# A change to a kernel

A Trainium2 kernel in Tile. Each change is traced through the code before it is run; then its result is given, and at the end why.

## The inputs

From the reference program:

~~~python
kernel_name = 'mk_adj_resnorm_d2_adj_512_0dd8aa'
def setup_inputs(seed: int = 0):
    np.random.seed(seed)
    _w = jnp.asarray
    def _rec_inputs():
        import jax
        import jax.numpy as jnp
        _gk = jax.random.key(seed)
        x = -0.0005207 + 1.001 * jax.random.normal(jax.random.fold_in(_gk, 1), (4096, 512), jnp.float32)
        _a = jax.random.bernoulli(jax.random.fold_in(_gk, 2), 0.00390625, (4096, 4096))
        _a = jnp.logical_or(_a, jnp.swapaxes(_a, -1, -2))
        _a = jnp.logical_or(_a, jnp.eye(4096, dtype=bool))
        _af = _a.astype(jnp.float32)
        adj = _af
        return x, adj
    x, adj = _rec_inputs()
    def _L0_gnn_setup():
        import jax, jax.numpy as jnp
        import numpy as np
        N, F, FH, H = (4096, 512, 64, 8)
        ALPHA = 0.2
        key = jax.random.key(seed)
        ks = jax.random.split(key, 6)
        X = jax.random.normal(ks[0], (N, F), dtype=jnp.float32)
        A = (jax.random.uniform(ks[1], (N, N)) < 0.02).astype(jnp.float32)
        glorot_w = (2.0 / (F + FH)) ** 0.5
        glorot_a = (2.0 / (FH + 1)) ** 0.5
        W = jax.random.normal(ks[2], (H, F, FH), dtype=jnp.float32) * glorot_w
        a_self = jax.random.normal(ks[3], (H, FH), dtype=jnp.float32) * glorot_a
        a_neigh = jax.random.normal(ks[4], (H, FH), dtype=jnp.float32) * glorot_a
        b = jnp.zeros((H, FH), dtype=jnp.float32)
        return {'X': X, 'A': A, 'W': W, 'a_self': a_self, 'a_neigh': a_neigh, 'b': b}
    _L0_gnn_all = _L0_gnn_setup()
    _L0_gnn_in = {k: v for k, v in _L0_gnn_all.items() if k in ('W', 'a_self', 'a_neigh', 'b', )}
    del _L0_gnn_all
    def _L1_gnn_setup():
        import jax, jax.numpy as jnp
        import numpy as np
        N = 4096
        DIM_IN = 512
        DIM_Q = 512
        DIM_K = 512
        N_GRAPHS = 32
        key = jax.random.key(seed)
        ks = jax.random.split(key, 9)
        x = jax.random.normal(ks[0], (N, DIM_IN), dtype=jnp.float32)
        b = jax.random.normal(ks[1], (N, N), dtype=jnp.float32)
        edge_encoding = jax.random.normal(ks[2], (N, N), dtype=jnp.float32)
        ptr = jnp.arange(N_GRAPHS + 1, dtype=jnp.int64) * (N // N_GRAPHS)
        s_in = 1.0 / np.sqrt(DIM_IN)
        Wq = jax.random.normal(ks[3], (DIM_Q, DIM_IN), dtype=jnp.float32) * s_in
        bq = jnp.zeros((DIM_Q,), dtype=jnp.float32)
        Wk = jax.random.normal(ks[4], (DIM_K, DIM_IN), dtype=jnp.float32) * s_in
        bk = jnp.zeros((DIM_K,), dtype=jnp.float32)
        Wv = jax.random.normal(ks[5], (DIM_K, DIM_IN), dtype=jnp.float32) * s_in
        bv = jnp.zeros((DIM_K,), dtype=jnp.float32)
        return {'x': x, 'b': b, 'edge_encoding': edge_encoding, 'ptr': ptr, 'Wq': Wq, 'bq': bq, 'Wk': Wk, 'bk': bk, 'Wv': Wv, 'bv': bv}
    _L1_gnn_all = _L1_gnn_setup()
    _L1_gnn_in = {k: v for k, v in _L1_gnn_all.items() if k in ('ptr', 'Wq', 'bq', 'Wk', 'bk', 'Wv', 'bv', )}
    del _L1_gnn_all
    return {
        "x": x,
        "adj": adj,
        "L0_gnn_W": _L0_gnn_in["W"],
        "L0_gnn_a_self": _L0_gnn_in["a_self"],
        "L0_gnn_a_neigh": _L0_gnn_in["a_neigh"],
        "L0_gnn_b": _L0_gnn_in["b"],
        "L1_gnn_ptr": _L1_gnn_in["ptr"],
        "L1_gnn_Wq": _L1_gnn_in["Wq"],
        "L1_gnn_bq": _L1_gnn_in["bq"],
        "L1_gnn_Wk": _L1_gnn_in["Wk"],
        "L1_gnn_bk": _L1_gnn_in["bk"],
        "L1_gnn_Wv": _L1_gnn_in["Wv"],
        "L1_gnn_bv": _L1_gnn_in["bv"],
    }
~~~

## The kernel

This version passes the check below. Parts that the changes do not touch are left out, as marked.

~~~python
import math
from contextlib import ExitStack
import concourse.bass as bass
import concourse.tile as tile
from concourse import mybir
from concourse.bass import ts
from concourse.masks import make_identity
from concourse._compat import with_exitstack
F32 = mybir.dt.float32
BF16 = mybir.dt.bfloat16
I32 = mybir.dt.int32
AF = mybir.ActivationFunctionType
OP = mybir.AluOpType
AX = mybir.AxisListType
PSUM = bass.MemoryType.PSUM
DRAM = bass.MemoryType.DRAM
P = 128
ALPHA = 0.2
EPS = 1e-5
OFF_MASK = -1000000.0
LOWEST = -3.4e38
def row_bcast(v, n):
    return bass.AP(tensor=v.tensor, offset=v.offset, ap=[[0, P], [1, n]])
# ... lines 24 to 41 left out
):
    nc = tc.nc
    N, F = x.shape
    H, _, FH = W.shape
    NT = N // P
    FC = F // P
    NPTR = ptr.shape[0]
    G = 4
    GF = G * FH
    NG = H // G
    HALF = N // 2
    scale = 1.0 / float(F) ** 0.5
    const = ctx.enter_context(tc.tile_pool(name="const", bufs=1))
    small = ctx.enter_context(tc.tile_pool(name="small", bufs=4))
    dram = ctx.enter_context(tc.tile_pool(name="dram", bufs=1, space=DRAM))
    h_d = dram.tile([N, GF * (NG - 1)], F32, name="h_d")
    x1_d = dram.tile([N, F], F32, name="x1_d")
    qT_d = dram.tile([F, N], F32, name="qT_d")
    ident = const.tile([P, P], F32, name="ident")
    make_identity(nc, ident)
    neg_half = const.tile([P, 1], F32, name="neg_half")
    nc.gpsimd.memset(neg_half, -0.5)
    def layernorm(dst, src):
        stats = small.tile([P, 6], F32, name="stats")
        nc.vector.bn_stats(stats, src)
        mv = small.tile([P, 2], F32, name="mv")
        nc.vector.bn_aggr(mv, stats)
        ve = small.tile([P, 1], F32, name="ve")
        nc.gpsimd.tensor_scalar_add(ve, mv[:, 1:2], EPS)
        rstd = small.tile([P, 1], F32, name="rstd")
        nc.gpsimd.tensor_tensor(rstd, ve, neg_half, OP.pow)
        nc.vector.tensor_scalar(dst, src, mv[:, 0:1], rstd, op0=OP.subtract, op1=OP.mult)
    def evacuate(i, dst, src):
        if i % 4 == 3:
            nc.vector.tensor_copy(dst, src)
        else:
            nc.scalar.copy(dst, src)
    gcol = const.tile([P, NT], F32, name="gcol")
    with tc.tile_pool(name="ids", bufs=1) as ids:
        p_i = ids.tile([P, NPTR], I32, name="p_i")
        nc.sync.dma_start(p_i, row_bcast(ptr, NPTR))
        p_f = ids.tile([P, NPTR], F32, name="p_f")
        nc.vector.tensor_copy(p_f, p_i)
        n_i = ids.tile([P, NT], I32, name="n_i")
        nc.gpsimd.iota(n_i, pattern=[[P, NT]], base=0, channel_multiplier=1)
        n_f = ids.tile([P, NT], F32, name="n_f")
# ... lines 88 to 93 left out
    with tc.tile_pool(name="head", bufs=1) as head, tc.tile_pool(
        name="xin", bufs=2
    ) as xin, tc.tile_pool(name="arow", bufs=3) as arow, tc.tile_pool(
        name="work", bufs=3
    ) as work, tc.tile_pool(name="pt", bufs=3) as ptp, tc.tile_pool(
        name="ps_t", bufs=3, space=PSUM
    ) as ps_t, tc.tile_pool(name="ps_o", bufs=2, space=PSUM) as ps_o:
        for g in range(NG):
            h0 = g * G
            w_sb = head.tile([P, FC, G, FH], F32, name="w_sb")
# ... lines 104 to 108 left out
            for name, v in (("as_b", a_self), ("an_b", a_neigh), ("b_b", b)):
                vecs[name] = head.tile([P, G, FH], F32, name=name)
# ... lines 111 to 114 left out
            feats = head.tile([P, NT, G, FH], F32, name="feats")
            s_col = head.tile([P, NT, G], F32, name="s_col")
            s_col2 = head.tile([P, NT, G], F32, name="s_col2")
            t_row = head.tile([P, G, N], F32, name="t_row")
            for j in range(NT):
                xt = xin.tile([P, F], F32, name="xt")
                nc.sync.dma_start(xt, x[ts(j, P), :])
                pt = ps_t.tile([P, FC, P], F32, name="ps_tr")
                for c in range(FC):
                    nc.tensor.transpose(pt[:, c, :], xt[:, ts(c, P)], ident)
                xT = xin.tile([P, FC, P], F32, name="xT")
                nc.scalar.copy(xT, pt)
                pf = ps_o.tile([P, GF], F32, name="ps_acc")
# ... lines 128 to 136 left out
                prod = xin.tile([P, G, FH], F32, name="prod")
                nc.vector.tensor_mul(prod, feats[:, j], vecs["as_b"])
                nc.vector.tensor_reduce(s_col[:, j, :], prod, AX.X, OP.add)
                prod = xin.tile([P, G, FH], F32, name="prod")
                nc.vector.tensor_mul(prod, feats[:, j], vecs["an_b"])
                t_col = small.tile([P, G], F32, name="t_col")
                nc.vector.tensor_reduce(t_col, prod, AX.X, OP.add)
                pb = ps_t.tile([P, G, P], F32, name="ps_tr")
# ... lines 145 to 150 left out
            for i in range(NT):
                a_half = []
                for q in range(2):
                    a_q = arow.tile([P, HALF], F32, name="a_q")
# ... lines 155 to 157 left out
                if g == NG - 1:
                    xt = xin.tile([P, F], F32, name="xt")
                    nc.sync.dma_start(xt, x[ts(i, P), :])
                    hp = xin.tile([P, GF * (NG - 1)], F32, name="hp")
                    nc.sync.dma_start(hp, h_d[ts(i, P), :])
                sums = small.tile([P, G], F32, name="sums")
                acc = ps_o.tile([P, G, FH], F32, name="ps_acc")
                for h in range(G):
                    d = work.tile([P, N], F32, name="d")
                    mx = small.tile([P, 2], F32, name="mx")
# ... lines 168 to 179 left out
                    nm = small.tile([P, 1], F32, name="nm")
# ... lines 181 to 184 left out
                    for k in range(NT // 8):
                        pt = ps_t.tile([P, 8, P], F32, name="ps_tr")
                        for u in range(8):
                            nc.tensor.transpose(pt[:, u, :], d[:, ts(8 * k + u, P)], ident)
                        pT = ptp.tile([P, 8, P], F32, name="pT")
# ... lines 190 to 199 left out
                rs = small.tile([P, G], F32, name="rs")
                nc.vector.reciprocal(rs, sums)
                o = xin.tile([P, G, FH], F32, name="o")
# ... lines 203 to 217 left out
    keep = ctx.enter_context(tc.tile_pool(name="keep", bufs=1))
    kT = keep.tile([P, FC, N], F32, name="kT")
    v_sb = keep.tile([P, NT, F], F32, name="v_sb")
    grow = keep.tile([P, N], BF16, name="grow")
    with tc.tile_pool(name="wts", bufs=1) as wts, tc.tile_pool(
        name="prep", bufs=3
    ) as prep, tc.tile_pool(name="x1T", bufs=2) as x1Tp, tc.tile_pool(
        name="ps_p", bufs=3, space=PSUM
    ) as ps_p, tc.tile_pool(name="ps_m", bufs=4, space=PSUM) as ps_m:
        wT = {}
        for name, w in (("k", Wk), ("v", Wv), ("q", Wq)):
            wT[name] = wts.tile([P, FC, F], F32, name="wT_" + name)
            for c in range(FC):
                wn = prep.tile([P, F], F32, name="xn")
                nc.sync.dma_start(wn, w[ts(c, P), :])
                pw = ps_p.tile([P, FC, P], F32, name="ps_tr")
# ... lines 234 to 236 left out
        bk_c = wts.tile([P, FC], F32, name="bk_c")
        bq_c = wts.tile([P, FC], F32, name="bq_c")
# ... lines 239 to 241 left out
        bv_b = wts.tile([P, F], F32, name="bv_b")
        nc.sync.dma_start(bv_b, row_bcast(bv, F))
        for k in range(NT // 4):
            pg = ps_p.tile([P, 4, P], F32, name="ps_tr")
# ... lines 246 to 251 left out
        for blk in range(NT // 4):
            x1T = x1Tp.tile([P, FC, 4, P], F32, name="x1T")
            for u in range(4):
                xn = prep.tile([P, F], F32, name="xn")
                nc.sync.dma_start(xn, x1_d[ts(4 * blk + u, P), :])
                px = ps_p.tile([P, FC, P], F32, name="ps_tr")
# ... lines 258 to 260 left out
            for c in range(FC):
                pk = ps_m.tile([P, 4 * P], F32, name="ps_mm")
# ... lines 263 to 273 left out
            for c in range(FC):
                pq = ps_m.tile([P, 4 * P], F32, name="ps_mm")
# ... lines 276 to 283 left out
                qs = prep.tile([P, 4 * P], F32, name="qs")
# ... lines 285 to 288 left out
            for u in range(4):
                pv = ps_m.tile([P, F], F32, name="ps_mm")
# ... lines 291 to 299 left out
    CH = 1024
    NB = 512
    with tc.tile_pool(name="rows", bufs=2) as rows, tc.tile_pool(
        name="score", bufs=2
    ) as score, tc.tile_pool(name="pt1", bufs=2) as ptp, tc.tile_pool(
        name="ps_s", bufs=2, space=PSUM
    ) as ps_s, tc.tile_pool(name="ps_t1", bufs=2, space=PSUM) as ps_t, tc.tile_pool(
        name="ps_o1", bufs=2, space=PSUM
    ) as ps_o:
        for i in range(NT):
            gi = gcol[:, i : i + 1]
            qT = rows.tile([P, FC, P], F32, name="qT")
            nc.sync.dma_start(qT, qT_d[:, ts(i, P)].rearrange("(c p) n -> p c n", p=P))
            x1t = rows.tile([P, F], F32, name="x1t")
            nc.sync.dma_start(x1t, x1_d[ts(i, P), :])
            s = score.tile([P, N], F32, name="s")
            mx = small.tile([P, N // NB], F32, name="mx1")
            a_c = None
            for n in range(N // NB):
                r = (n * NB) % CH
                if r == 0:
                    a_c = rows.tile([P, CH], F32, name="a_c")
                    nc.sync.dma_start(a_c, adj[ts(i, P), n * NB : n * NB + CH])
                pq = ps_s.tile([P, NB], F32, name="ps_qk")
# ... lines 324 to 334 left out
                w = rows.tile([P, NB], F32, name="w")
# ... lines 336 to 344 left out
            nm = small.tile([P, 1], F32, name="nm1")
            nc.vector.tensor_reduce(nm, mx, AX.X, OP.max, negate=True)
            den = small.tile([P, 1], F32, name="den")
            nc.scalar.activation(s, s, AF.Exp, bias=nm, scale=1.0, accum_out=den)
            nc.vector.scalar_tensor_tensor(s, grow, gi, s, op0=OP.is_equal, op1=OP.mult)
            po = ps_o.tile([P, F], F32, name="ps_pv")
            for k in range(NT // 8):
                pt = ps_t.tile([P, 8, P], F32, name="ps_tr")
                for u in range(8):
                    nc.tensor.transpose(pt[:, u, :], s[:, ts(8 * k + u, P)], ident)
                pT = ptp.tile([P, 8, P], F32, name="pT1")
# ... lines 356 to 361 left out
            rd = small.tile([P, 1], F32, name="rd")
            nc.vector.reciprocal(rd, den)
            y = rows.tile([P, F], F32, name="y")
# ... lines 365 to 368 left out
def broadcast_rows(v, parts, n):
    return bass.AP(tensor=v.tensor, offset=v.offset, ap=[[0, parts], [1, n]])
# ... lines 371 to 389 left out
):
    nc = tc.nc
    N, F = x.shape
    H, _, FH = W.shape
    NT = N // P
    FC = F // P
    PR = H // 2
    FP = 2 * FH
    BIG = 2.0**70
    MORE = 6
    FP8 = mybir.dt.float8e4
    C = 1024
    CT = C // P
    NCH = N // C
    HB = C // 2
    CK = 1024
    NPTR = ptr.shape[0]
    scale = 1.0 / float(F) ** 0.5
    S_MAX = 30.0
    P_MAX = math.exp((1.0 - ALPHA) * S_MAX)
    ctx.enter_context(tc.manual_schedule(engines={mybir.EngineType.PE}))
    const = ctx.enter_context(tc.tile_pool(name="fconst", bufs=1))
    first_pass = ExitStack()
    early = first_pass.enter_context(tc.tile_pool(name="early", bufs=1, side="right"))
    small = ctx.enter_context(tc.tile_pool(name="fsmall", bufs=3))
    dram = ctx.enter_context(tc.tile_pool(name="fdram", bufs=1, space=DRAM))
    g_d = dram.tile([PR, NT // 4, P, 4 * FP], F32, name="g_d")
    f_d = dram.tile([PR, NT // 4, P, 4 * 2 * FP], F32, name="f_d")
    pu_d = dram.tile([2 * H, N], F32, name="pu_d")
    at_d = dram.tile([NCH, NT, P, C], F32, name="at_d")
    hs_d = dram.tile([N, FP * (PR - 1)], F32, name="hs_d")
    ident = const.tile([P, P], F32, name="ident_f")
    make_identity(nc, ident)
    NE = 3 * H
    comb = const.tile([P, 2, H + 1], F32, name="comb")
    odd = ident.rearrange("p (o s n) -> p s n o", o=2, s=2)
    for q in range(2):
        nc.vector.tensor_reduce(comb[:, q, H:], odd[:, q, NE : NE + 1, :], AX.X, OP.add)
        part = const.tile([P, NE], F32, name=f"part{q}")
# ... lines 429 to 432 left out
    neg_half = const.tile([P, 1], F32, name="neg_half_f")
    nc.gpsimd.memset(neg_half, -0.5)
    neg_half_4 = const.tile([P, 4], F32, name="neg_half_4")
    nc.gpsimd.memset(neg_half_4, -0.5)
    neg_quarter = const.tile([P, 1], F32, name="neg_quarter")
    nc.gpsimd.memset(neg_quarter, -0.25)
    ones_col = const.tile([P, 1], F32, name="ones_col")
    nc.gpsimd.memset(ones_col, 1.0)
    ident_b = const.tile([P, P], BF16, name="ident_b")
    nc.vector.tensor_copy(ident_b, ident)
    stack = const.tile([P, 2 * H], F32, name="stack")
# ... lines 444 to 449 left out
    d_all = const.tile([P, NT, H], F32, name="d_all")
    pu_all = const.tile([P, NT, 2, H], F32, name="pu_all")
    p_all, u_all = pu_all[:, :, 0, :], pu_all[:, :, 1, :]
    n0 = const.tile([P, NT], F32, name="n0")
    nb_all = const.tile([P, NT, H], F32, name="nb_all")
    e_all = early.tile([P, NT, 2, H], F32, name="e_all")
    e_b = const.tile([P, NT, H, 6], BF16, name="e_b")
    e_p = early.tile([P, NT, 32], BF16, name="e_p")
    nc.vector.memset(e_p, 0.0)
    nc.vector.memset(e_p[:, :, NE : NE + 1], 1.0)
    z_all = const.tile([P, NT, H], F32, name="z_all")
    binp = const.tile([P, N * N // (P * CK)], F32, name="binp")
    S_col = const.tile([P, PR], F32, name="S_col")
    def layernorm(tiles):
        n = len(tiles)
        stats = small.tile([P, n, 6], F32, name="stats_f")
        mv = small.tile([P, n, 2], F32, name="mv_f")
# ... lines 467 to 469 left out
        rstd = small.tile([P, n], F32, name="rstd_f")
# ... lines 471 to 476 left out
    gfp = ctx.enter_context(tc.tile_pool(name="gs", bufs=2))
    fsp = ctx.enter_context(tc.tile_pool(name="fs", bufs=2))
    atp = ctx.enter_context(tc.tile_pool(name="at", bufs=6))
    qp = ctx.enter_context(tc.tile_pool(name="q", bufs=6))
    sgp = ctx.enter_context(tc.tile_pool(name="marks", bufs=18))
    rowp = ctx.enter_context(tc.tile_pool(name="rows_f", bufs=2))
    urowp = ctx.enter_context(tc.tile_pool(name="urows", bufs=1))
    evp = ctx.enter_context(tc.tile_pool(name="ev", bufs=1))
    hp_ = ctx.enter_context(tc.tile_pool(name="hout", bufs=1))
    ckp = ctx.enter_context(tc.tile_pool(name="ck", bufs=2))
    ps0 = ctx.enter_context(tc.tile_pool(name="ps_misc", bufs=1, space=PSUM))
    banks = [ps0]
    def misc(shape, dtype=F32):
        banks.append(banks.pop(0))
        return banks[-1].tile(shape, dtype, name="ps_m")
    turns = {"at": 0, "q": 0}
    more = {}
    def ring(name, pool, n):
        if name not in more:
            return pool
        k = turns[name] % (n + more[name][1])
        turns[name] += 1
        return pool if k < n else more[name][0]
    ats = {}
    a_bs = {}
    pools = {}
    pools["adj"] = first_pass.enter_context(tc.tile_pool(name="adjp", bufs=3, side="right"))
    def load_adjacency(c, j):
        a_b = pools["adj"].tile([P, CT, 4 * P], FP8, name="a_b8")
        a_bs[c, j] = a_b
        return nc.gpsimd.dma_start(
            a_b, adj[ts(c, C), j * P : (j + 4) * P].rearrange("(t p) n -> p t n", p=P)
        )
    with tc.tile_pool(name="setup1", bufs=1, side="right") as one, tc.tile_pool(
        name="setup2", bufs=2, side="right"
    ) as two, tc.tile_pool(name="setup3", bufs=3, side="right") as three, tc.tile_pool(
        name="xtp", bufs=4, side="right"
    ) as xtp, tc.tile_pool(name="ps_setup", bufs=7, space=PSUM) as pss:
        NB = NT // 4
        xts, xTs, sts, pu_js, rows = {}, {}, {}, {}, {}
        def tile_j(x, u):
            return x.rearrange("p (q n k) -> p q n k", q=2, k=2)[:, u // 2, :, u % 2]
        def load_rows(k):
            xts[k] = []
            for u in range(4):
                xt = xtp.tile([P, F], F32, name="xt_f")
                nc.sync.dma_start(xt, x[ts(4 * k + u, P), :])
                xts[k].append(xt)
        load_rows(0)
        w_sb = one.tile([P, FC, H * FH], F32, name="w_sb_f")
# ... lines 527 to 531 left out
        a_b2 = two.tile([P, PR, 2, FP], F32R, name="fst").bitcast(F32)
# ... lines 533 to 539 left out
        b_row = one.tile([P, H * FH], F32, name="b_row")
        nc.sync.dma_start(b_row, broadcast_rows(b, P, H * FH))
        b_col = one.tile([P, PR], F32, name="b_col")
# ... lines 543 to 546 left out
        wa = one.tile([P, FC, 32], F32, name="wa")
        nc.vector.memset(wa, 0.0)
        for c in range(FC):
            for k in range(2):
                prod = three.tile([P, H, FH], F32, name="fb")
# ... lines 552 to 555 left out
        xs = one.tile([P, FC, NB], F32, name="xs")
        def turn_rows(k):
            xT = xTs[k] = two.tile([P, FC, 4, P], F32, name="xT_f")
            for c in range(FC):
                pt = pss.tile([P, 4, P], F32, name="ps_set")
                for u in range(4):
                    nc.tensor.transpose(pt[:, u, :], xts[k][u][:, ts(c, P)], ident)
                nc.scalar.activation(
                    xT[:, c], pt, AF.Identity, accum_out=xs[:, c, k : k + 1]
                )
        def scores(k):
            ps = pss.tile([P, 4 * P], F32, name="ps_set")
            for c in range(FC):
                nc.tensor.matmul(
                    ps[32 * c : 32 * c + 32, :],
                    wa[:, c, :],
                    xTs[k][:, c].rearrange("p u n -> p (u n)"),
                    start=True,
                    stop=True,
                )
            st = sts[k] = one.tile([P, 4 * P], F32, name="st")
            nc.scalar.copy(st, ps)
        def exponentials(k):
            blk = slice(4 * k, 4 * k + 4)
            pts = pss.tile([P, 4, 2, H], F32, name="ps_set")
            for u in range(4):
                nc.tensor.matmul(
# ... lines 583 to 585 left out
                    start=(u == 0),
                    stop=True,
                    skip_group_check=True,
                )
            s_c, t_c = pts[:, :, 0, :], pts[:, :, 1, :]
# ... lines 591 to 593 left out
            pu_j = pu_js[k] = two.tile([P, 4, 2, H], F32, name="pu_j")
# ... lines 595 to 600 left out
            for i in range(2):
                src = e_all[:, blk, i, :]
                rest = small.tile([P, 4, H], F32, name="rest")
# ... lines 604 to 611 left out
        def rows_of_exponentials(k):
            pr = pss.tile([2 * H, 4, P], F32, name="ps_set")
            for u in range(4):
                nc.tensor.transpose(
                    pr[:, u, :], pu_js[k][:, u].rearrange("p k h -> p (k h)"), ident
                )
            row = rows[k] = one.tile([2 * H, 4 * P], F32, name="pu_row")
            nc.scalar.copy(
                row.rearrange("p (q n k) -> p q k n", q=2, k=2),
                pr.rearrange("p (q k) n -> p q k n", q=2),
            )
            nc.gpsimd.dma_start(pu_d[:, ts(k, 4 * P)], row)
        def columns_of_exponentials(k):
            pc = pss.tile([P, 4, 2 * H], F32, name="ps_set")
            for u in range(4):
                nc.tensor.transpose(pc[:, u, :], rows[k][:, ts(u, P)], ident[: 2 * H, : 2 * H])
            nc.vector.tensor_copy(
                pu_all[:, 4 * k : 4 * k + 4].rearrange("p u k h -> p u (k h)"), pc
            )
        def features(k, u):
            pf = pss.tile([P, H * FH], F32, name="ps_set")
            for c in range(FC):
                nc.tensor.matmul(
                    pf,
                    tile_j(xTs[k][:, c].rearrange("p u n -> p (u n)"), u),
                    w_sb[:, c, :],
                    start=(c == 0),
                    stop=(c == FC - 1),
                )
            fb = three.tile([P, H, FH], F32, name="fb")
            nc.vector.tensor_add(fb.rearrange("p h o -> p (h o)"), pf, b_row)
            return fb
        def scaled_features(k, u, fb):
            j = 4 * k + u
            gst = two.tile([P, PR, 2, FH], F32, name="gst")
            nc.vector.tensor_tensor(
                gst.rearrange("p r h o -> p (r h) o"),
                fb,
                e_all[:, j, 1, :, None].to_broadcast([P, H, FH]),
                OP.mult,
            )
            fst = two.tile([P, PR, 2, FP], F32R, name="fst")
            fr = fb.rearrange("p (r h) o -> p r (h o)", h=2)
            nc.scalar.activation(fst[:, :, 0, :], fr, AF.Copy, scale=-1.0)
            nc.vector.scalar_tensor_tensor(
                fst[:, :, 1, :],
                fr,
                -1.0,
                fst[:, :, 0, :].bitcast(F32),
                op0=OP.mult,
                op1=OP.subtract,
            )
            for dst, n, src in (
                (g_d, FP, gst.rearrange("p r h o -> p r (h o)")),
                (f_d, 2 * FP, fst.rearrange("p r s n -> p r (s n)").bitcast(F32)),
            ):
                nc.gpsimd.dma_start(dst[:, k, :, ts(u, n)].rearrange("r p n -> p r n"), src)
        turn_rows(0)
        for k in range(NB):
            if k + 1 < NB:
                load_rows(k + 1)
            fbs = [features(k, 0)]
            if k == 0:
                fbs.append(features(k, 1))
                scores(0)
            else:
                exponentials(k)
            if k + 1 < NB:
                turn_rows(k + 1)
            if k == 0:
                exponentials(0)
            scaled_features(k, 0, fbs[0])
            if k:
                fbs.append(features(k, 1))
            scaled_features(k, 1, fbs[1])
            fbs.append(features(k, 2))
            scaled_features(k, 2, fbs[2])
            if k + 1 < NB:
                scores(k + 1)
            rows_of_exponentials(k)
            fbs.append(features(k, 3))
            scaled_features(k, 3, fbs[3])
            columns_of_exponentials(k)
            if k in (4, 5, 6):
                tc.keep_in_program_order(load_adjacency(0, 4 * (k - 4)))
        xsum = one.tile([P, FC], F32, name="xsum")
        nc.vector.tensor_reduce(xsum, xs, AX.X, OP.add)
        pS = pss.tile([P, PR], F32, name="ps_set")
        for r in range(PR):
            for c in range(FC):
                nc.tensor.matmul(
                    pS[:, r : r + 1],
                    w_sb[:, c, ts(r, FP)],
                    xsum[:, c : c + 1],
                    start=(c == 0),
# ... lines 707 to 711 left out
    psa = ctx.enter_context(tc.tile_pool(name="ps_acc_f", bufs=1, space=PSUM))
    dens = psa.tile([P, HB], F32, name="dens")
    nc.vector.memset(dens, 0.0)
    okp = const.tile([P, 1], F32, name="okp")
    tot = const.tile([1, 2], F32, name="tot")
    def kind_of_scores(lp):
        ok = lp.tile([P, 5], F32, name="ok")
        ext = lp.tile([P, 5], F32, name="ext")
        for i, (v, op) in enumerate(
            ((p_all, OP.max), (d_all, OP.max), (p_all, OP.min), (d_all, OP.min))
        ):
            rows = lp.tile([P, NT], F32, name="rows")
            nc.vector.tensor_reduce(rows, v, AX.X, op)
            nc.vector.tensor_reduce(ext[:, i : i + 1], rows, AX.X, op)
        nc.vector.tensor_reduce(ext[:, 4:5], n0, AX.X, OP.min)
        nc.vector.tensor_scalar(ok[:, 0:2], ext[:, 0:2], P_MAX, None, op0=OP.is_le)
        nc.vector.tensor_scalar(ok[:, 2:4], ext[:, 2:4], 1.0 / P_MAX, None, op0=OP.is_ge)
        nc.vector.tensor_scalar(ok[:, 4:5], ext[:, 4:5], N / 2.0, None, op0=OP.is_ge)
        nc.vector.tensor_reduce(okp, ok, AX.X, OP.add)
    def kind_of_graphs(lp):
        p_i = lp.tile([NPTR, 1], I32, name="p_if")
        nc.sync.dma_start(p_i, ptr[:, None])
        p_f = lp.tile([NPTR, 1], F32, name="p_ff")
        nc.vector.tensor_copy(p_f, p_i)
        n_i = lp.tile([NPTR, 2, NT], I32, name="n_if")
        nc.gpsimd.iota(n_i, pattern=[[P - 1, 2], [P, NT]], base=0, channel_multiplier=0)
        n_f = lp.tile([NPTR, 2, NT], F32, name="n_ff")
        nc.vector.tensor_copy(n_f, n_i)
        nc.vector.tensor_scalar(n_f, n_f, p_f, None, op0=OP.is_ge)
        yield 0.0
        pg = misc([1, 2 * NT])
        nc.tensor.matmul(
            pg, ones_col[:NPTR], n_f.rearrange("p a b -> p (a b)"), start=True, stop=True
        )
        gid = lp.tile([1, 2, NT], F32, name="gid")
        nc.vector.tensor_copy(gid.rearrange("p a b -> p (a b)"), pg)
        same = lp.tile([1, NT], F32, name="same")
        nc.vector.tensor_tensor(same, gid[:, 0, :], gid[:, 1, :], OP.is_equal)
        new = lp.tile([1, NT], F32, name="new")
        nc.vector.memset(new, 1.0)
        nc.vector.tensor_tensor(new[:, 1:], gid[:, 0, 1:], gid[:, 1, : NT - 1], OP.not_equal)
        nc.vector.tensor_mul(same, same, new)
        nc.vector.tensor_reduce(tot[:, 0:1], same, AX.X, OP.add)
        yield 0.3
    def kind_of_inputs(lp):
        bad = lp.tile([P, 2], F32, name="bad")
        nc.vector.tensor_reduce(bad[:, 0:1], binp, AX.X, OP.add)
        nc.vector.tensor_scalar(bad[:, 1:2], bad[:, 0:1], 0.0, None, op0=OP.is_le)
        nc.vector.tensor_add(okp, okp, bad[:, 1:2])
        yield 0.0
        pk = misc([1, 1])
        nc.tensor.matmul(pk, okp, ones_col, start=True, stop=True)
        nc.vector.tensor_add(tot[:, 1:2], tot[:, 0:1], pk)
        nc.vector.tensor_scalar(tot[:, 0:1], tot[:, 1:2], 6.0 * P + NT - 0.5, None, op0=OP.is_lt)
        nc.vector.tensor_copy(flag, tot[:, 0:1])
        yield 0.3
    L1 = {}
    def weights_of_layer_1(keep, wp):
        L1["M"] = keep.tile([P, FC, F], F32, name="M_sb")
        L1["wvT"] = keep.tile([P, FC, F], F32, name="wvT")
        L1["zb"] = keep.tile([P, FC], F32, name="zb")
        L1["ub"] = keep.tile([P, F], F32, name="ub")
        L1["cb"] = keep.tile([P, 1], F32, name="cb")
        L1["bv"] = keep.tile([P, F], F32, name="bv_row")
        nc.sync.dma_start(L1["bv"], broadcast_rows(bv, P, F))
        cols = {}
        for name, v in (("q", bq), ("k", bk)):
            cols[name] = wp.tile([P, FC], F32, name="b_" + name)
# ... lines 780 to 784 left out
        for name, w in (("q", Wq), ("k", Wk), ("v", Wv)):
            yield 6.0
            ws[name] = wp.tile([P, FC, F], F32, name="w_" + name)
            nc.sync.dma_start(ws[name], w.rearrange("(c p) f -> p c f", p=P))
        yield 6.0
        for m in range(FC):
            pm = misc([P, F])
# ... lines 792 to 799 left out
            nc.scalar.mul(L1["M"][:, m, :], pm, scale)
            yield 3.7
        for o in range(FC):
            pv = misc([P, FC, P])
# ... lines 804 to 806 left out
            if o % 2:
                yield 1.3
        pz = misc([P, FC])
        for m in range(FC):
# ... lines 811 to 818 left out
        nc.scalar.mul(L1["zb"], pz, scale)
        yield 2.0
        pu = misc([P, F])
        pc = misc([P, 1])
        kb = wp.tile([P, FC, P], F32, name="kb")
        nc.vector.tensor_copy(kb, cols["k"][:, :, None].to_broadcast([P, FC, P]))
        for dst, rhs in ((pu, ws["q"]), (pc, cols["q"][:, :, None])):
            for o in range(FC):
                nc.tensor.matmul(
# ... lines 828 to 830 left out
        nc.scalar.mul(L1["cb"], pc, scale)
        yield 4.5
    def layer_1(blk, x1b, lp, lp1, lp2):
        x1T = lp2.tile([P, FC, 4 * P], F32, name="x1T")
        for u in range(4):
# ... lines 836 to 839 left out
            if u == 1:
                yield
        a4 = lp.tile([P, 4, P], F32, name="a4")
        nc.sync.dma_start(
# ... lines 844 to 850 left out
        off = small.tile([P, 4], F32, name="off")
        rr = small.tile([P, 4], F32, name="rr")
        yield
        zT = lp1.tile([P, FC, 4 * P], F32, name="zT")
        for c in range(FC):
# ... lines 856 to 865 left out
            if c == 1:
                for u in range(4):
# ... lines 868 to 870 left out
                    xu = lp.tile([P, F], F32, name="y_f")
# ... lines 872 to 880 left out
        ns = lp1.tile([P, 4, P], F32, name="ns")
        nm = small.tile([P, 4], F32, name="nm_f")
# ... lines 883 to 903 left out
        nc.gpsimd.tensor_sub(nm, nm, rr)
        nc.gpsimd.tensor_scalar(nm, nm, 0.0, None, op0=OP.min)
        eb = small.tile([P, 4], F32, name="eb")
        nc.gpsimd.tensor_add(eb, nm, rr)
        den = small.tile([P, 4], F32, name="den_f")
# ... lines 909 to 917 left out
        e0 = small.tile([P, 4], F32, name="e0")
# ... lines 919 to 921 left out
        rd = small.tile([P, 4], F32, name="rd_f")
        nc.vector.reciprocal(rd, e0)
        yield
        vs = {}
        def values(u):
            pv = misc([P, F])
            for f in range(FC):
                nc.tensor.matmul(
                    pv,
                    x1T[:, f, ts(u, P)],
                    L1["wvT"][:, f, :],
                    start=(f == 0),
                    stop=(f == FC - 1),
                )
            vs[u] = lp.tile([P, F], F32, name="v_t")
            nc.vector.tensor_add(vs[u], pv, L1["bv"])
        def rows_out(us):
            ys = []
            for u in us:
                po = misc([P, F])
                nc.tensor.matmul(po, pT[:, u, :], vs[u], start=True, stop=True)
                y = lp.tile([P, F], F32, name="y_f")
                nc.vector.scalar_tensor_tensor(
                    y, po, rd[:, u : u + 1], x1b[:, u, :], op0=OP.mult, op1=OP.add
                )
                ys.append(y)
            layernorm(ys)
            for i, u in enumerate(us):
                queue = nc.sync if blk >= NT // 4 - 2 else nc.gpsimd
                queue.dma_start(out[ts(4 * blk + u, P), :], ys[i])
        values(0)
        pp = misc([P, 4, P])
        for u in range(4):
            nc.tensor.transpose(pp[:, u, :], ns[:, u, :], ident)
        pT = lp1.tile([P, 4, P], F32, name="pT_f")
        nc.scalar.copy(pT, pp)
        values(1)
        yield
        rows_out((0, 1))
        yield
        values(2)
        values(3)
        yield
        rows_out((2, 3))
        yield
    checked = []
    def bring(r, c, j):
        if r:
            at = ats[r, c, j] = ring("at", atp, 6).tile([P, C], F32R, name="at")
            nc.sync.dma_start(at.bitcast(F32), at_d[c, j])
            return
        if j % 2:
            return
        if j % 4 == 0 and (c, j) not in a_bs:
            load_adjacency(c, j)
        pairs = a_bs[c, j - j % 4].rearrange("p t n -> p (t n)").bitcast(BF16)
        pairs = pairs.rearrange("p (t k n) -> p t k n", t=CT, k=2)[:, :, j % 4 // 2, :]
        pt = misc([P, CT, P], BF16)
        for t in range(CT):
            nc.tensor.transpose(pt[:, t, :], pairs[:, t, :], ident_b)
        both = pt.rearrange("p t n -> p (t n)").bitcast(FP8).rearrange("p (n k) -> p n k", k=2)
        for k in range(2):
            at = ats[r, c, j + k] = ring("at", atp, 6).tile([P, C], F32R, name="at")
            nc.scalar.copy(at, both[:, :, k])
            nc.gpsimd.dma_start(at_d[c, j + k], at.bitcast(F32))
    def load_block():
        k = len(checked)
        per = N // CK
        if k < per * NT:
            ck = ckp.tile([P, CK], F32, name="ck")
            nc.sync.dma_start(ck, adj[ts(k // per, P), ts(k % per, CK)])
            checked.append(ck)
    def check_block(k):
        ck = checked[k]
        tc.keep_in_program_order(nc.scalar.activation(ck, ck, AF.Square, bias=neg_half))
        nc.scalar.activation(
            ck, ck, AF.Abs, bias=neg_quarter, accum_out=binp[:, k : k + 1]
        )
    def rows_of_layer_0(blk, hst, lp):
        x1b = lp.tile([P, 4, F], F32, name="x1b")
        for u in range(4):
            it = 4 * blk + u
            nc.sync.dma_start(x1b[:, u, :], x[ts(it, P), :])
            hp = lp.tile([P, F - FP], F32, name="hp_l")
            nc.sync.dma_start(hp, hs_d[ts(it, P), :])
            for dst, src in (
                (x1b[:, u, : F - FP], hp),
                (x1b[:, u, F - FP :], hst[:, it % CT, :]),
            ):
                nc.vector.scalar_tensor_tensor(dst, src, 0.0, dst, op0=OP.max, op1=OP.add)
        layernorm([x1b[:, u, :] for u in range(4)])
        return x1b
    def sums_to_rows(r, c, acc, accf, ae, u_row, later_by):
        its = slice(c * CT, (c + 1) * CT)
        pair = slice(2 * r, 2 * r + 2)
        y = evp.tile([P, C], F32, name="ys")
# ... lines 1018 to 1026 left out
        dcs = evp.tile([P, HB], F32, name="dcs")
        nc.scalar.copy(dcs, dens)
        if r == 0:
            aes = pools["aes"].tile([P, HB], F32, name="aes")
            nc.scalar.copy(aes, ae)
        def pieces():
            if r < PR - 1:
                yield later_by
            if r == 0:
                pz = misc([P, CT, H + 1])
                for t in range(CT):
                    nc.tensor.matmul(
                        pz[:, t, :],
                        aes[:, ts(t % 4, P)],
                        comb[:, t // 4, :],
                        start=(t == 0),
                        stop=True,
                        skip_group_check=True,
                    )
                nc.vector.tensor_scalar(
# ... lines 1047 to 1049 left out
                nc.vector.tensor_tensor(
                    z, u_all[:, its, :], n0[:, its, None].to_broadcast([P, CT, H]), OP.mult
                )
                nc.vector.tensor_tensor(z, pz[:, :, :H], z, OP.add)
                yield 1.5
            pd = misc([P, 4, P])
            for t in range(4):
                nc.tensor.transpose(pd[:, t, :], dcs[:, ts(t, P)], ident)
            parts = small.tile([P, 2, 4, 2, 2], F32, name="parts")
# ... lines 1059 to 1068 left out
            rd = small.tile([P, CT, 2], F32, name="rd2")
# ... lines 1070 to 1073 left out
            if r == 0:
                yield 0.6
            hst = hp_.tile([P, CT, FP], F32, name="hst")
            for t4 in range(0, CT, 4):
                fin = misc([P, 4, FP])
                for t in range(4):
                    nc.tensor.transpose(fin[:, t, :], y[:, ts(t4 + t, P)], ident)
                nc.vector.tensor_tensor(
                    hst[:, t4 : t4 + 4, :].rearrange("p t (h o) -> p t h o", h=2),
                    fin.rearrange("p t (h o) -> p t h o", h=2),
                    rd[:, t4 : t4 + 4, :, None].to_broadcast([P, 4, 2, FH]),
                    OP.mult,
                )
                if t4 == 0:
                    if r == PR - 1:
                        first = rows_of_layer_0(2 * c, hst, pools["lp"])
                    if r == 0:
                        yield 0.6
            if r < PR - 1:
                nc.gpsimd.dma_start(
                    hs_d[ts(c, C), ts(r, FP)].rearrange("(t p) n -> p t n", p=P), hst
                )
            else:
                args = pools["lp"], pools["lp1"], pools["lp2"]
                plan["p"] = plan["b"]
                plan["a"] = layer_1(2 * c, first, *args)
                def second():
                    rows = rows_of_layer_0(2 * c + 1, hst, pools["lp"])
                    plan["b"] = layer_1(2 * c + 1, rows, *args)
                    yield
                plan["R"] = second()
            yield 1.8
        return pieces()
    work = []
    ends = []
    PLAN = ("Ep", ""), ("pp", ""), ("p", "a"), ("Ra", "a"), ("a", "b"), ("ba", "b"), ("ab", ""), (
        "aaba",
        "",
    )
    plan = {"p": None, "b": None}
    def run_plan(todo):
        for k in todo:
            gen = ends[0] if k == "E" else plan[k]
            if gen is not None:
                next(gen)
            if k == "E":
                ends.pop(0)
    state = {"credit": 0.0, "worked": True}
    def run_pieces(budget):
        state["credit"] += budget
        while state["credit"] > 0.0 and (work or ends):
            queue = ends if ends and (state["worked"] or not work) else work
            state["worked"] = queue is work
            try:
                state["credit"] -= next(queue[0])
            except StopIteration:
                queue.pop(0)
        if not (work or ends):
            state["credit"] = 0.0
    steps = [(r, c, j) for r in range(PR) for c in range(NCH) for j in range(NT)]
    def main_pass(r, ae=None, wide=4):
        for c in range(NCH):
            p_row = []
            for h in range(2):
                p_row.append(rowp.tile([P, C], F32, name=f"p_row{h}"))
                nc.sync.dma_start(p_row[h], broadcast_rows(pu_d[2 * r + h, ts(c, C)], P, C))
            u_row = urowp.tile([P, C], F32, name="u_row")
# ... lines 1141 to 1145 left out
            def pieces(c, group, place):
                if r == PR - 1 and c:
                    run_plan(PLAN[group][place])
                elif place == (r == 0):
                    run_pieces(0.75 * wide)
            acc = psa.tile([P, 2, HB], F32, name="acc")
            accf = psa.tile([P, 2, HB], F32, name="accf")
            marks = {}
            for j0 in range(0, NT, wide):
# ... lines 1155 to 1157 left out
                for k in range(j0 // 4, (j0 + wide) // 4):
                    f_s[k] = fsp.tile([P, 4, 2, FP], F32R, name="f_s")
# ... lines 1160 to 1162 left out
                    g_s[k] = gfp.tile([P, 4, 2, FH], F32, name="g_s")
# ... lines 1164 to 1167 left out
                follow = [
                    x
                    for x in steps[at_step + wide : at_step + 2 * wide]
                    if x[0] == r or 0 < r < x[0] and (x[0] < PR - 1 or x[2] < 4)
                ]
                qs = {}
                for j in cycle:
                    for h in range(2):
                        hh = 2 * r + h
                        q = qs[j, h] = ring("q", qp, 6).tile([P, C], F32, name="q")
# ... lines 1178 to 1181 left out
                        mark = marks[j, h] = sgp.tile([P, C], FP8, name="mark")
                        if j % 4 == 3 and h == 1:
                            nc.vector.tensor_scalar(
                                mark, q, d_j, None, op0=OP.is_gt, saturate=False
                            )
                        else:
                            nc.scalar.activation(
                                mark,
# ... lines 1190 to 1195 left out
                for j in cycle:
                    for w in range(2):
                        for s in range(2):
                            nc.tensor.matmul(
                                accf[:, s, :],
                                f_s[j // 4][:, j % 4, w, :],
                                ats[r, c, j][:, ts(s, HB)],
                                start=(j == 0 and w == 0),
                                stop=(j == NT - 1 and w == 1),
                            )
                first = wide // 2 if r == 0 or wide == 4 else 6
                for x_ in follow[:first]:
                    bring(*x_)
                if r:
                    pieces(c, j0 // 4, 0)
                for j in cycle:
                    for s in range(2):
                        for o in range(0, FP, 32):
                            h = o // FH
                            nc.tensor.matmul(
                                acc[o : o + 32, s, :],
                                g_s[j // 4][:, j % 4, h, o % FH : o % FH + 32],
                                qs[j, h][:, ts(s, HB)],
                                start=(j == 0),
                                stop=(j == NT - 1),
                            )
                pieces(c, j0 // 4, 1)
                done_j = j0 + wide
                for j in range(done_j - 8, done_j) if done_j % 8 == 0 else ():
                    for s in range(2):
                        for h in range(2):
                            lo = 32 * (2 * s + h)
                            nc.tensor.matmul(
                                dens[lo : lo + 6, :],
                                e_b[:, j, 2 * r + h, :],
                                marks[j, h][:, ts(s, HB)],
                                start=(j == 0),
                                stop=(j == NT - 1),
                            )
                if r == 0:
                    for j in cycle:
                        a_j = ats[r, c, j].bitcast(BF16).rearrange("p (n k) -> p n k", k=2)
                        for s in range(2):
                            lo = 32 * (2 * (j % 2) + s)
                            nc.tensor.matmul(
                                ae[lo : lo + NE + 1, :],
                                e_p[:, j, : NE + 1],
                                a_j[:, ts(s, HB), 1],
                                start=(j < 2),
                                stop=(j >= NT - 2),
                            )
                for x_ in follow[first:]:
                    bring(*x_)
                group_0 = (at_step - NT * NCH) // 4
                for group in range(group_0, group_0 + wide // 4) if r else ():
                    if group == 0:
                        load_block()
                        load_block()
                    for _ in range(1 + (group % 3 == 2)):
                        check_block(done[0])
                        done[0] += 1
                        load_block()
            ends.append(sums_to_rows(r, c, acc, accf, ae, u_row, 0.75 * wide))
    done = [0]
    keep = ctx.enter_context(tc.tile_pool(name="keep_f", bufs=1))
    wide_passes = ExitStack()
    at2 = wide_passes.enter_context(tc.tile_pool(name="more_at", bufs=MORE))
    q2 = wide_passes.enter_context(tc.tile_pool(name="more_q", bufs=2))
    more["at"], more["q"] = (at2, MORE), (q2, 2)
    with tc.tile_pool(name="ps_ae", bufs=1, space=PSUM) as psx, tc.tile_pool(
        name="aes", bufs=1
    ) as pools["aes"]:
        ae = psx.tile([P, HB], F32, name="ae")
        nc.vector.memset(ae, 0.0)
        banks.append(psx)
        main_pass(0, ae, wide=8)
        run_pieces(999.0)
        banks.remove(psx)
    first_pass.close()
    banks.extend([ctx.enter_context(tc.tile_pool(name="ps_misc2", bufs=2, space=PSUM))] * 2)
    for x_ in steps[NT * NCH : NT * NCH + 8]:
        bring(*x_)
    with tc.tile_pool(name="wl1", bufs=1, side="right") as wp:
        work.append(weights_of_layer_1(keep, wp))
        work.append(kind_of_graphs(wp))
        kind_of_scores(wp)
        main_pass(1, wide=8)
        for gen in work:
            for _ in gen:
                pass
        work.clear()
    main_pass(2, wide=8)
    more.clear()
    wide_passes.close()
    with tc.tile_pool(name="lp", bufs=2) as lp, tc.tile_pool(
        name="lp1", bufs=1
    ) as lp1, tc.tile_pool(name="lp2", bufs=2) as lp2:
        pools.update(lp=lp, lp1=lp1, lp2=lp2)
        main_pass(3)
        plan["K"] = kind_of_inputs(lp1)
        run_plan("bEpppaaRaaKKbbababaababbbb")
@with_exitstack
def tile_gat_then_graph_attention(ctx: ExitStack, tc: tile.TileContext, *args: bass.AP):
    nc = tc.nc
    keep = ctx.enter_context(tc.tile_pool(name="flag", bufs=1))
    flag = keep.tile([1, 1], I32, name="flag")
    adjacency_streamed_path(tc, flag, *args)
    other = nc.values_load(flag[0:1, 0:1], min_val=0, max_val=1)
    with tc.If(other > 0):
        general_path(tc, *args)
_INS = [
# ... lines 1307 to 1320 left out
_OUTS = [((4096, 512), "float32")]
def kernel(**inputs):
    import numpy as _np
    import concourse.bacc as _bacc
    import concourse.tile as _tile
    from concourse import mybir as _mybir
    from concourse.bass_utils import run_bass_kernel_spmd as _run
    nc = _bacc.Bacc("TRN2", target_bir_lowering=False, num_devices=1)
    arrays, args = {}, []
    for name in _INS:
        a = _np.ascontiguousarray(inputs[name])
        arrays[f"in_{name}_dram"] = a
        args.append(nc.dram_tensor(f"in_{name}_dram", a.shape, _mybir.dt.from_np(a.dtype), kind="ExternalInput").ap())
    for i, (shape, dtype) in enumerate(_OUTS):
        dt = _mybir.dt.from_np(_np.dtype(dtype))
        args.append(nc.dram_tensor(f"out_{i}_dram", shape, dt, kind="ExternalOutput").ap())
    with _tile.TileContext(nc) as tc:
        tile_gat_then_graph_attention(tc, *args)
    r = _run(nc, [arrays], core_ids=[0])
# ... lines 1340 to 1342 left out
~~~

## The check

Each version is built for the chip and then run in the instruction-level simulator with its race detector on. The run must end, and the outputs must be finite and agree with the reference within bounds. A version can fail by a data race, a semaphore race, a deadlock, NaN or inf, wrong values, a read of memory that it has not written, or a refusal by the build. The simulator fills memory that was never written with NaN and refuses most reads of bytes that still belong to an earlier tile. Tile gives a tile its slot at its first write; tiles of one tag take their slots in the order in which the code first writes them, while other ready work may be reordered; a deadlock over slots is found when the kernel is built. The race detector takes semaphore waits and drains, with what follows from them, as order. Queue order serves between TensorE's matmuls and transposes, except in the row-tile case below; on another engine it does not order a compute instruction's write after an earlier compute instruction's read, whatever the distance. It also counts as data races, when nothing orders them, two engines on one PSUM bank and 32-partition quadrant, reads included; two matmuls from different row tiles of one tiling mode into one bank and quadrant; and two Pool instructions in which different Q7 cores both read or both write the same 16 partitions, the cores being counted from each operand's start partition. A wait on an engine's compute instruction covers its earlier compute instructions. Most reads of SBUF or PSUM bytes last written under another tensor's name are refused, padding included.

## Change 1, to the kernel above

~~~diff
--- before.py
+++ after.py
@@ -683,6 +683,7 @@
             scaled_features(k, 0, fbs[0])
             if k:
                 fbs.append(features(k, 1))
+                columns_of_exponentials(k - 1)
             scaled_features(k, 1, fbs[1])
             fbs.append(features(k, 2))
             scaled_features(k, 2, fbs[2])
@@ -691,7 +692,6 @@
             rows_of_exponentials(k)
             fbs.append(features(k, 3))
             scaled_features(k, 3, fbs[3])
-            columns_of_exponentials(k)
             if k in (4, 5, 6):
                 tc.keep_in_program_order(load_adjacency(0, 4 * (k - 4)))
         xsum = one.tile([P, FC], F32, name="xsum")
@@ -709,6 +709,7 @@
         nc.vector.scalar_tensor_tensor(
             S_col, b_col, float(N), pS, op0=OP.mult, op1=OP.add
         )
+        columns_of_exponentials(NB - 1)
     psa = ctx.enter_context(tc.tile_pool(name="ps_acc_f", bufs=1, space=PSUM))
     dens = psa.tile([P, HB], F32, name="dens")
     nc.vector.memset(dens, 0.0)
@@ -728,6 +729,7 @@
         nc.vector.tensor_scalar(ok[:, 2:4], ext[:, 2:4], 1.0 / P_MAX, None, op0=OP.is_ge)
         nc.vector.tensor_scalar(ok[:, 4:5], ext[:, 4:5], N / 2.0, None, op0=OP.is_ge)
         nc.vector.tensor_reduce(okp, ok, AX.X, OP.add)
+        yield 0.0
     def kind_of_graphs(lp):
         p_i = lp.tile([NPTR, 1], I32, name="p_if")
         nc.sync.dma_start(p_i, ptr[:, None])
@@ -1027,7 +1029,8 @@
         dcs = evp.tile([P, HB], F32, name="dcs")
         nc.scalar.copy(dcs, dens)
         if r == 0:
-            aes = pools["aes"].tile([P, HB], F32, name="aes")
+            aes = hp_.tile([P, CT, FP], F32, name="hst")
+            aes = aes.rearrange("p t n -> p (t n)")[:, :HB]
             nc.scalar.copy(aes, ae)
         def pieces():
             if r < PR - 1:
@@ -1095,7 +1098,6 @@
                 )
             else:
                 args = pools["lp"], pools["lp1"], pools["lp2"]
-                plan["p"] = plan["b"]
                 plan["a"] = layer_1(2 * c, first, *args)
                 def second():
                     rows = rows_of_layer_0(2 * c + 1, hst, pools["lp"])
@@ -1106,11 +1108,9 @@
         return pieces()
     work = []
     ends = []
-    PLAN = ("Ep", ""), ("pp", ""), ("p", "a"), ("Ra", "a"), ("a", "b"), ("ba", "b"), ("ab", ""), (
-        "aaba",
-        "",
-    )
-    plan = {"p": None, "b": None}
+    PLAN = [("bE", ""), ("bb", ""), ("b", "a"), ("Ra", "a"), ("a", "b"), ("ba", "b")]
+    PLANS = PLAN + [("ab", ""), ("aaba", "")], PLAN + [("a", ""), ("aa", "a")]
+    plan = {"b": None}
     def run_plan(todo):
         for k in todo:
             gen = ends[0] if k == "E" else plan[k]
@@ -1118,12 +1118,11 @@
                 next(gen)
             if k == "E":
                 ends.pop(0)
-    state = {"credit": 0.0, "worked": True}
+    state = {"credit": 0.0}
     def run_pieces(budget):
         state["credit"] += budget
         while state["credit"] > 0.0 and (work or ends):
-            queue = ends if ends and (state["worked"] or not work) else work
-            state["worked"] = queue is work
+            queue = ends or work
             try:
                 state["credit"] -= next(queue[0])
             except StopIteration:
@@ -1145,7 +1144,7 @@
                 )
             def pieces(c, group, place):
                 if r == PR - 1 and c:
-                    run_plan(PLAN[group][place])
+                    run_plan(PLANS[c == NCH - 1][group][place])
                 elif place == (r == 0):
                     run_pieces(0.75 * wide)
             acc = psa.tile([P, 2, HB], F32, name="acc")
@@ -1262,14 +1261,11 @@
     at2 = wide_passes.enter_context(tc.tile_pool(name="more_at", bufs=MORE))
     q2 = wide_passes.enter_context(tc.tile_pool(name="more_q", bufs=2))
     more["at"], more["q"] = (at2, MORE), (q2, 2)
-    with tc.tile_pool(name="ps_ae", bufs=1, space=PSUM) as psx, tc.tile_pool(
-        name="aes", bufs=1
-    ) as pools["aes"]:
+    with tc.tile_pool(name="ps_ae", bufs=1, space=PSUM) as psx:
         ae = psx.tile([P, HB], F32, name="ae")
         nc.vector.memset(ae, 0.0)
         banks.append(psx)
         main_pass(0, ae, wide=8)
-        run_pieces(999.0)
         banks.remove(psx)
     first_pass.close()
     banks.extend([ctx.enter_context(tc.tile_pool(name="ps_misc2", bufs=2, space=PSUM))] * 2)
@@ -1278,7 +1274,7 @@
     with tc.tile_pool(name="wl1", bufs=1, side="right") as wp:
         work.append(weights_of_layer_1(keep, wp))
         work.append(kind_of_graphs(wp))
-        kind_of_scores(wp)
+        work.append(kind_of_scores(wp))
         main_pass(1, wide=8)
         for gen in work:
             for _ in gen:
@@ -1293,7 +1289,7 @@
         pools.update(lp=lp, lp1=lp1, lp2=lp2)
         main_pass(3)
         plan["K"] = kind_of_inputs(lp1)
-        run_plan("bEpppaaRaaKKbbababaababbbb")
+        run_plan("bEbbbbbaaRaaKKbbababaababbbb")
 @with_exitstack
 def tile_gat_then_graph_attention(ctx: ExitStack, tc: tile.TileContext, *args: bass.AP):
     nc = tc.nc
~~~

### Trace

1. The diff in order.
   - Setup: `columns_of_exponentials` moves to one block later, with a last call after `S_col` (ring `ps_set`, tile `pu_row`, array `pu_all`).
   - `kind_of_scores` gains `yield 0.0` and becomes a generator.
   - `aes` moves from its own pool to tag `hst` of `hp_` (bufs=1), viewed as `[P, 512]`.
   - `plan["p"]` goes; `PLAN` becomes `PLANS`, with a variant for the last chunk.
   - `run_pieces` takes ends before work.
   - Pool `aes` and `run_pieces(999.0)` go.
   - `kind_of_scores(wp)` joins `work`.
   - The final plan string changes.

2. Setup columns. NB = 32/4 = 8. At k=0 the `if k` branch is skipped. At k=1 the call reads `rows[0]`, at k=4 `rows[3]`, at k=7 `rows[6]`, and the call after the loop reads `rows[7]`. All eight blocks of `pu_all` are written, once each. `pu_row` has one slot: is `rows[k-1]` overwritten before it is read? In trip k the call comes before `rows_of_exponentials(k)`, whose `row` is the next first write in that slot. The TensorE transposes that read the old row are therefore earlier in program order, and the new write waits only on earlier instructions. The last call is still inside the `with`, so `one` and `pss` are open. `pc` takes a slot of seven and `tensor_copy` frees it at once; it needs only `rows[k-1]`, whose copy is long issued.

3. Readers of `pu_all`. The printed ones are `u_all` in the pieces of r=0 and `p_all` in `kind_of_scores`, both after the setup block. Main-pass rows come from `pu_d`, which `rows_of_exponentials` writes as before. Part of `exponentials` is left out; its printed lines name `pu_j` and `e_all`.

4. `aes` in the `hst` slot. The tile is `[P, 8, 128]` F32, 1024 elements; the flat view's first 512 match `ae` `[P, HB]` with HB=512. The copy writes all 512 under this tile's name, and `aes[:, ts(t % 4, P)]` covers columns 0 to 511, so no byte is read that another name wrote. The operand is a fp32 SBUF stationary of 128x128, legal for TensorE; ScalarE may read PSUM and write SBUF.

5. Can the single slot cycle? First writes run aes(0), hst(0), aes(1), hst(1), and so on. aes(c) is written in `sums_to_rows(0, c)`, and must follow the release of hst(c-1), whose last reader is the DMA to `hs_d` in the pieces of c-1. Have those pieces run by then? With wide=8 each of 4 groups adds 6.0. The costs are 6, 1.5, 0.6, 0.6 and 1.8, 10.5 in all. Group 0 pays the 6, group 1 pays the other 4.5 and the generator ends. So hst(c-1) is complete in program order two groups before aes(c). Inside one generator the `pz` matmuls read aes before `hst` is first written by `tensor_tensor`. No cycle; Tile's release waits order the copy after the DMA.

6. Dropped `run_pieces(999.0)`. The pieces of (0,3) now run in pass 1. What do they need that has been closed? `ae` is read by the eager copy in `sums_to_rows`, before `psx` closes. `aes`, `y` and `dcs` lie in `hp_` and `evp`, still open. `misc` picks from `banks` at call time: `psx` is removed and `ps_misc2` added before pass 1, so the list is valid. `early` (`e_all`, `e_p`) is closed: the printed r=0 lines name `u_all`, `n0`, `comb` and `z`, fed from const. Lines 1047 to 1049 are left out but are the arguments and end of one `tensor_scalar` and the binding of `z`. Lines 1059 to 1073 ran for r=1 to 3 after `early` closed in the passing version too.

7. Are `ys` and `dcs` (bufs=1) freed before `sums_to_rows(1, 0)` rewrites them? Credit was reset to 0 when (0,2) finished with no work left. In pass 1 group 0 pays 6 and group 1 pays 4.5, ending (0,3); the remaining 1.5 goes to `work`. So they are freed in the first chunk, before the rewrite.

8. `kind_of_scores` as a generator. A generator runs only if advanced: `work` holds it third, and the loop after `main_pass(1)` exhausts any generator left, inside the `wl1` block. It reads `n0` for all 32 tiles; chunk 3 of `n0` is written by (0,3), which `queue = ends or work` finishes before any work begins. `okp` is then written before `kind_of_inputs` adds to it. `state["worked"]` has no remaining printed use.

9. Plans by count. In the old table a per chunk: 1 in group 2, 2 in group 3, 1 each in 4, 5, 6, 3 in group 7, that is 9. b: 1, 2, 1, 1 in groups 4 to 7, then 4 as p, also 9. New, c=1: b is None until R, a takes 9, b takes 1+2+1+1=5. c=2: `bE` 6, `bb` 8, `b` 9, then R replaces a finished b. c=3 uses `PLANS[1]`: the old b ends 9 the same way; a is 1, 3, 4, 5, 6, 8, 9; the new b stands at 3. Final string: b4, E, five b to 9; then a a R a a is 4, K twice, and the tail has five a and nine b. Every generator gets 9. `p` appears in no string, and the tables have 8 entries for groups 0 to 7.

10. E runs once per call: for r=3 the only yield in its generator is `yield 1.8`, after `plan["R"]` is set. At r=3, c=0 the end of (2,3) is paid: 3 per group, 6 + 1.8, finished in group 2. Thus `ends[0]` is (3, c-1) at each E, and (3,3) at the last.

11. Slots of the layer-1 pools. `x1b` has 2: at E, a is finished and b live, so the new one is the second; at R, b has taken 9. `x1T` likewise: a1 follows b9. `hst` of (3, c-1) is read last by R in group 3, before the next E. `zT` and `ns` have 1: b3 falls between a5 and a6 as before, and b4 now follows a9, which only loosens it.

12. Among the new neighbours are b6 before E in chunks 2 and 3, and b4 before E in the final. For b4 the generator's middle (parts of 856 to 921) is left out; whether a `misc` tile stays open over that yield is not printed. The visible PSUM tiles are drained inside their own step, and TensorE order stays the program's. No failure follows from a printed line.

13. Weighing. Nothing found breaks an order, a count or a slot. The riskiest new access is `aes` in the single `hst` slot; the generator's own order (`pz` before `hst`) and the 10.5 of 24 credit close it. Second is the late (0,3) end, closed by `queue = ends or work`. The forecast is that the version passes, with the unseen middle of `layer_1` as the remaining doubt.

Verdict before the run: it passes the check (chance of passing: 82 in 100).

### Result

The version passed the check.

## Why change 1 passed

A near version deadlocked:

~~~text
DeadlockException: Deadlock detected!
Tile u_row_6962 (needed by I-6963, InstDMACopy from kernel.py::1142) is waiting for a slot of tag 'u_row' (without tag= or offset=, a tile's tag is its name) of pool 'urows' (bufs=1); all of that tag's slots are held by u_row_6013.
Tile ys_6953 (needed by I-6954, InstTensorScalarPtr from kernel.py::1020) is waiting for a slot of tag 'ys' (without tag= or offset=, a tile's tag is its name) of pool 'ev' (bufs=1); all of that tag's slots are held by ys_5977.
[cut]
~~~

From that version to this one:

~~~diff
--- before.py
+++ after.py
@@ -1119,10 +1119,9 @@
             if k == "E":
                 ends.pop(0)
-    state = {"credit": 0.0, "worked": True}
+    state = {"credit": 0.0}
     def run_pieces(budget):
         state["credit"] += budget
         while state["credit"] > 0.0 and (work or ends):
-            queue = ends if ends and (state["worked"] or not work) else work
-            state["worked"] = queue is work
+            queue = ends or work
             try:
                 state["credit"] -= next(queue[0])
~~~

The risky place is the first chunk of pass 1. Without `run_pieces(999.0)`, the pieces of (0,3) start there, and `ys` and `dcs` have one slot each. Every read of `y` by `nc.tensor.transpose(fin[:, t, :], y[:, ts(t4 + t, P)], ident)` must be emitted before `sums_to_rows(1, 0)` rewrites `ys`. The chunk grants 4 × 6.0 = 24 credit.

`queue = ends or work` spends it on the end first: 6.0 in group 0, then 1.5, 0.6, 0.6 and 1.8 in group 1. The end is finished in group 1, two groups before the chunk ends, in the order of code.

The near version alternated. Pass 0 leaves `worked` False, so work goes first: 6.0 in group 0, the end's 6.0 in group 1, work's 6.0 in group 2, then the end's 1.5 and another 6.0 of work in group 3. The end stops after two of five yields, with its `fin` transposes not emitted.

The message fits: `ys_6953` waits for `ys_5977`, and `u_row_6962` waits for `u_row_6013`, whose reader is likely stuck behind `ys_6953`. TensorE is scheduled manually, so the late transposes likely sit behind matmuls that need the blocked slots.

The rule is inferred from code and message: where the readers' engine keeps program order, the safe form is to emit a one-slot tile's old readers before its next first write. In the original kernel `run_pieces(999.0)` protected this.

On a chip. No chip run of this version is shown, and a pass in the simulator leaves that open.

The trace in hindsight. The forecast was right. Step 7 decided it: it asked whether `ys` and `dcs` are freed before `sums_to_rows(1, 0)` and got 6 + 4.5 = 10.5 of 24, with 1.5 left for work. Its credit reset after (0,2) also recounts.

Step 11 is too wide in "b4 now follows a9": that holds only for the b generator begun in chunk 3, under `PLANS[1]`; in chunks 1 and 2, and in the tail of the final string, b4 comes after a6 and before a7.

Step 12 left open whether a `misc` tile stays live over b4 in the unprinted part of `layer_1`; the pass shows only that no failure came of it. Step 8 rested on unprinted lines for the writer of `n0`, steps 6 and 3 partly on left-out lines too.

To carry over. When a flush of deferred pieces is removed, count by the budget how many of their yields run before the next first write of each one-slot tile they still read, under the exact rule that picks the queue.
